# A change to a kernel

A Trainium2 kernel in raw Bass. Each change is traced through the code before it is run; then its result is given, and at the end why.

## The inputs

From the reference program:

~~~python
kernel_name = 'mk_prb_d1_jaxref_r4_ea4e85'
~~~

The reference program's inputs, by name, type and shape:

~~~text
L0_attn_x: float32 [16, 512, 256]
L0_attn_wq: float32 [256, 8, 128]
L0_attn_wk: float32 [256, 8, 128]
L0_attn_wv: float32 [256, 8, 128]
L0_attn_wo: float32 [8, 128, 256]
L0_ffn_k0: bool [512, 1024]
L0_ffn_k1: bool [1024, 1024]
L0_ffn_k2: bool [1024, 256]
L0_ffn_s0: float32 []
L0_ffn_s1: float32 []
L0_ffn_s2: float32 []
~~~

## The kernel

This version passes the check below.

~~~python
from contextlib import ExitStack
import concourse.bass as bass
from concourse import mybir
F32 = mybir.dt.float32
F16 = mybir.dt.float16
I32 = mybir.dt.int32
U8 = mybir.dt.uint8
ALU = mybir.AluOpType
ACT = mybir.ActivationFunctionType
AX = mybir.AxisListType
NB = 16
T = 512
M = 256
H = 8
G = NB * H
EPS = 1e-5
HI, LO = 0, 1
WIDTH = [128 * (i + 1) for i in range(4)]
S_OFF = {3: 0, 2: 512, 0: 896, 1: 1024}
S_FILLS = [(3,), (2, 0), (1,)]
SQUARE = {3: (0, 0, 4), 2: (0, 1, 4), 1: (1, 0, 2), 0: (1, 1, 2)}
SQ_AT = [0, 2048]
SQ_SIZE = [1024, 512]
PV_RUNS = [(0, 0, 2, 4), (1, 0, 2, 4), (2, 0, 2, 4), (3, 0, 3, 4), (0, 1, 0, 2), (1, 1, 1, 2)]
ORING = 10
TRING = 3
FIRST = 2
LAST = ((-1, range(0, 5)), (0, range(5, 7)), (1, range(7, 8)))
DELAY = dict(hi=0, lo=10, swap=2, straight=8, crossed=8, qhi=22, qhi_w=11, qlo=32, bias=0, exp=10, exp_i=0,
             inv=22, high=24, high_i=5, low=38, low_i=3, turned=42, x_hi=40, x_lo=50, x_turned=61)
class Queue:
    def __init__(self, sem):
        self.items, self.sem, self.count, self.seen = [], sem, 0, {}
    def wait(self, *events):
        for sem, value in events:
            if self.seen.get(id(sem), 0) < value:
                self.seen[id(sem)] = value
                self.items.append(lambda e, s=sem, v=value: e.wait_ge(s, v))
    def put(self, make, signal=True):
        if not signal:
            self.items.append(make)
            return None
        self.count += 1
        self.items.append(lambda e: make(e).then_inc(self.sem, 1))
        return (self.sem, self.count)
    def dma(self, make, sem, value):
        self.items.append(lambda e: make(e).then_inc(sem, 16))
        return (sem, value)
    def play(self, e):
        for item in self.items:
            item(e)
def block_kernel(nc, x, wq, wk, wv, wo, k0, k1, k2, s3, cosT, sinT, out):
    ctx = ExitStack()
    with ctx:
        def sb(name, shape, dt=F32):
            return ctx.enter_context(nc.sbuf_tensor(name, shape, dt))
        def sem(name):
            return ctx.enter_context(nc.semaphore(name))
        W = {n: sb("w" + n, [128, 2, 2048], F16) for n in "qkvo"}
        W0 = sb("w0", [128, 2, 1024], F16)
        W1 = sb("w1", [128, 8, 1024], F16)
        W2 = sb("w2", [128, 8, 256], F16)
        COS = sb("cos", [128, T])
        SIN = sb("sin", [128, T])
        MASK = sb("mask", [128, T])
        ID = sb("ident", [128, 128])
        X = sb("xnat", [128, 2, 4, M])
        XP = sb("xp", [128, 2, 4, M], F16)
        XT = sb("xT", [128, 2, 2, 4, 2, 128], F16)
        QK = sb("qk", [128, 2, 4, T], F16)
        TA = sb("ta", [128, TRING, T])
        TB = sb("tb", [128, TRING, T])
        V = sb("v", [128, 2, 4, 1024], F16)
        O = sb("o", [128, ORING, 2, T], F16)
        P = sb("p", [128, 2, 1280])
        PH = sb("ph", [128, 2, 3072], F16)
        PT = sb("pt", [128, 2, 24, 128], F16)
        H0 = sb("h0", [128, 2, 8, T], F16)
        H1 = sb("h1", [128, 2, 8, T], F16)
        BN = sb("bn", [128, 2, 4, 6])
        MV = sb("mv", [128, 2, 4, 2])
        VE = sb("ve", [128, 2, 4])
        RS = sb("rs", [128, 2, 4])
        HALF = sb("half", [128, 4])
        MX = sb("mx", [128, 4, 4])
        NM = sb("nm", [128, 4, 4])
        SM = sb("sm", [128, 4, 4])
        RI = sb("ri", [128, 4, 4])
        RK = sb("rk", [128, 4, 4])
        S3 = sb("s3", [128, 3])
        DG = sb("dg", [128, 4])
        AR = sb("ar", [128, 4])
        P2 = sb("p2", [128, 4])
        KN = sb("kn", [128, 4])
        SG = sb("sg", [128, 8])
        SC = sb("sc", [128, 8])
        AM = P[:, 1, 0:256].rearrange("p (i n) -> p i n", i=2)
        ONES = P[:, 1, 256:384]
        BANK = [ctx.enter_context(nc.psum_tensor(f"bank{i}", [128, 512], F32)) for i in range(8)]
        def xn(b):
            if b == 0:
                return XP[:].rearrange("p s t m -> p (s t m)").bitcast(F32).rearrange("p (t m) -> p t m", t=4)
            return XT[:, b % 2].rearrange("p s t c n -> p (s t c n)").bitcast(F32).rearrange("p (t m) -> p t m", t=4)
        stage = {
            "q": V[:, 0].rearrange("p a b -> p (a b)").bitcast(F32),
            "k": V[:, 1].rearrange("p a b -> p (a b)").bitcast(F32),
            "v": PH[:].rearrange("p r n -> p (r n)")[:, 0:4096].bitcast(F32),
            "o": O[:, 4:8].rearrange("p a b c -> p (a b c)").bitcast(F32),
        }
        stage3 = {n: v.rearrange("p (c n) -> p c n", c=1 if n == "o" else 2) for n, v in stage.items()}
        K1S = O[:, 0:4].rearrange("p a b c -> p (a b c)").bitcast(U8)
        K0S = O[:, 4:6].rearrange("p a b c -> p (a b c)").bitcast(U8)
        K2S = O[:, 8:9].rearrange("p a b c -> p (a b c)").bitcast(U8)
        pe, dve, act, pool = (Queue(sem("s_" + n)) for n in ("pe", "dve", "act", "pool"))
        sp = Queue(None)
        s_w = {n: sem("s_w" + n) for n in "qkvo"}
        s_k = [sem(f"s_k{i}") for i in range(3)]
        s_cos, s_sin, s_s3 = sem("s_cos"), sem("s_sin"), sem("s_s3")
        s_xt = sem("s_xt")
        s_x = [sem("s_x0"), sem("s_x1")]
        s_first = sem("s_first")
        s_pt = [sem("s_pt0"), sem("s_pt1")]
        s_out = [[sem(f"s_out{i}{f}") for f in range(2)] for i in range(2)]
        done = {}
        def x_load(b):
            if b >= 2:
                for f in range(2):
                    sp.wait(done["out", b - 2, f])
            src = x[b].rearrange("(t p) m -> p t m", p=128)
            done["x", b] = sp.dma(lambda e: e.dma_start(X[:, b % 2], src), s_x[b % 2], 16 * (b // 2 + 1))
        def w_load(n, src):
            done["w_in", n] = sp.dma(lambda e: e.dma_start(stage3[n] if n != "o" else stage[n].rearrange("p (h m) -> p h m", h=H), src),
                                     s_w[n], 16)
        def k_load(i, dst, src):
            done["k_in", i] = sp.dma(lambda e: e.dma_start(
                dst.bitcast(I32).rearrange("p (c n) -> p c n", c=src.shape[0] // 128),
                src.rearrange("(c p) n -> p c n", p=128)), s_k[i], 16)
        first = x[0].rearrange("(t p) m -> p t m", p=128)
        done["x_first"] = sp.dma(lambda e: e.dma_start(X[:, 0, 0:2], first[:, 0:2]), s_first, 16)
        done["x", 0] = sp.dma(lambda e: e.dma_start(X[:, 0, 2:4], first[:, 2:4]), s_x[0], 16)
        done["s3"] = sp.dma(lambda e: e.dma_start(S3[:], s3), s_s3, 16)
        k_load(0, K0S, k0)
        k_load(1, K1S, k1)
        w_load("q", wq.rearrange("(c p) h d -> p c (h d)", p=128))
        w_load("k", wk.rearrange("(c p) h d -> p c (h d)", p=128))
        done["cos"] = sp.dma(lambda e: e.dma_start(COS[:], cosT), s_cos, 16)
        done["sin"] = sp.dma(lambda e: e.dma_start(SIN[:], sinT), s_sin, 16)
        k_load(2, K2S, k2)
        w_load("v", wv.rearrange("(c p) h d -> p c (h d)", p=128))
        x_load(1)
        def last_load():
            sp.wait(done["k0_diff", 0], done["k0_diff", 1])
            w_load("o", wo.rearrange("h d m -> d h m"))
        c = pool.put(lambda e: e.memset(ID[:], 0.0))
        m = pool.put(lambda e: e.memset(MASK[:], 0.0))
        done["am_zero"] = pool.put(lambda e: e.memset(AM, 0.0))
        done["ones"] = pool.put(lambda e: e.memset(ONES, 1.0))
        done["half"] = pool.put(lambda e: e.memset(HALF[:], -0.5))
        pool.wait(c)
        done["ident"] = pool.put(lambda e: e.affine_select(
            out=ID[:], in_=ID[:], compare_op=ALU.not_equal, fill=1.0, base=0,
            pattern=[[-1, 128]], channel_multiplier=1))
        pool.wait(m)
        done["mask"] = pool.put(lambda e: e.affine_select(
            out=MASK[:, 384:512], in_=MASK[:, 384:512], compare_op=ALU.is_ge, fill=-1e30, base=0,
            pattern=[[-1, 128]], channel_multiplier=1))
        def pads():
            pool.wait(done["W", "v", 0], done["W", "v", 1])
            for r in range(2):
                for i in (2, 0):
                    for s in (HI, LO):
                        q, row, n = SQUARE[i]
                        a = SQ_AT[q] + s * SQ_SIZE[q] + row * n * 128 + WIDTH[i]
                        done["pad"] = pool.put(lambda e, r=r, a=a: e.memset(PH[:, r, a:a + 128], 0.0))
        def norm(b):
            r = b % 2
            if b == 0:
                dve.wait(done["x_first"])
            else:
                dve.wait(done["x", b])
            for t in range(4):
                if b == 0 and t == 2:
                    dve.wait(done["x", b])
                bn = dve.put(lambda e, t=t: e.bn_stats(BN[:, r, t, :], X[:, r, t, :]))
            dve.wait(bn)
            for t in range(4):
                mv = dve.put(lambda e, t=t: e.bn_aggr(MV[:, r, t, :], BN[:, r, t, :]))
            dve.wait(mv)
            ve = dve.put(lambda e: e.tensor_scalar(VE[:, r, :], MV[:, r, :, 1], EPS, 2.0 ** -12, ALU.add, ALU.mult))
            pool.wait(ve, done["half"])
            done["rstd", b] = pool.put(lambda e: e.tensor_tensor(RS[:, r, :], VE[:, r, :], HALF[:], ALU.pow))
        def norm_apply(b):
            r = b % 2
            dve.wait(done["rstd", b])
            if b >= 2:
                dve.wait(done["qk", 8 * b - 9, 1], done["v", b - 2, 1, 3], done["l0", b - 2, 7])
            for t in range(4):
                done["xn", b] = done["xn", b, t] = dve.put(lambda e, t=t: e.tensor_scalar(
                    xn(b)[:, t, :], X[:, r, t, :], MV[:, r, t, 0:1], RS[:, r, t:t + 1], ALU.subtract, ALU.mult))
        def largest(i, n):
            dve.wait(done["w_in", n], done["am_zero"])
            done["largest", i] = dve.put(lambda e: e.tensor_reduce(AM[:, i // 2, i % 2:i % 2 + 1], stage3[n], AX.XY, ALU.max,
                                                                   apply_absolute_value=True))
        def turn_largest(i):
            pe.wait(done["largest", i], done["largest", i + 1], done["am_zero"], done["ident"])
            f = Fill(("am", i))
            f.mm((0, 128), AM[:, i // 2], ID[:], True, True)
            f.end([("am_max", i)])
            dve.wait(done[f.key])
            done["am_max", i] = dve.put(lambda e: e.tensor_reduce(AR[:, i:i + 1], f.ps[:, 0:128], AX.X, ALU.max))
        def powers(i, least):
            dve.wait(done["am_max", i])
            a = dve.put(lambda e: e.tensor_scalar(AR[:, i:i + 1], AR[:, i:i + 1], least, None, ALU.max))
            dve.wait(a)
            a = dve.put(lambda e: e.tensor_scalar(AR[:, i + 1:i + 2].bitcast(I32), AR[:, i:i + 1].bitcast(I32),
                                                  0x7F800000, None, ALU.bitwise_and))
            dve.wait(a)
            a = dve.put(lambda e: e.tensor_scalar(DG[:, i:i + 2], ID[:, 0:2], AR[:, i + 1:i + 2], 2.0 ** -6,
                                                  ALU.mult, ALU.mult))
            pe.wait(a, done["ones"])
            f = Fill(("p2", i))
            f.mm((0, 2), ONES, DG[:, i:i + 2], True, True)
            f.end([("KN", i)])
            dve.wait(done[f.key])
            a = dve.put(lambda e: e.tensor_scalar(P2[:, i:i + 2], f.ps[:, 0:2], 1.0, None, ALU.mult))
            dve.wait(a)
            done["KN", i] = dve.put(lambda e: e.reciprocal(KN[:, i:i + 2], P2[:, i:i + 2]))
        def split_w(n, i, part, parts):
            c = 1 if n == "o" else 2
            w = 2048 // c // parts
            src = stage3[n][:, :, part * w:part * w + w]
            dst = [W[n][:, s, :].rearrange("p (c n) -> p c n", c=c)[:, :, part * w:part * w + w] for s in (HI, LO)]
            act.wait(done["KN", i - i % 2], done["w_in", n])
            hi = act.put(lambda e: e.activation(dst[HI], src, ACT.Copy, scale=KN[:, i:i + 1]))
            dve.wait(hi)
            done["W", n, part] = dve.put(lambda e: e.scalar_tensor_tensor(
                dst[LO], src, KN[:, i:i + 1], dst[HI], ALU.mult, ALU.subtract))
        def signs():
            dve.wait(done["s3"])
            a = dve.put(lambda e: e.tensor_scalar(SG[:, 0:3], S3[:], 0.0, None, ALU.is_ge))
            dve.wait(a)
            done["signs"] = dve.put(lambda e: e.tensor_scalar(SG[:, 0:3], SG[:, 0:3], 2.0, -1.0, ALU.mult, ALU.add))
        def ffn_scales():
            dve.wait(done["signs"])
            dve.put(lambda e: e.tensor_scalar(SG[:, 3:4], SG[:, 1:2], 2.0 ** -8, None, ALU.mult))
            dve.put(lambda e: e.tensor_scalar(SG[:, 4:5], SG[:, 1:2], -2.0 ** -9, None, ALU.mult))
            a = dve.put(lambda e: e.tensor_tensor(SC[:, 2:4], S3[:, 0:2], SG[:, 0:2], ALU.mult))
            done["k1_signs"] = a
            dve.wait(a)
            a = dve.put(lambda e: e.tensor_scalar(SC[:, 4:5], SC[:, 2:3], SC[:, 3:4], 64.0, ALU.mult, ALU.mult))
            dve.wait(a)
            done["ffn_scale"] = dve.put(lambda e: e.tensor_scalar(SC[:, 5:6], SC[:, 4:5], S3[:, 2:3], None, ALU.mult))
        def halves(v, half):
            return v.rearrange("p (c n) -> p c n", c=2)[:, :, half * 512:half * 512 + 512]
        def subtract_k0(half):
            dve.wait(done["k_in", 0])
            done["k0_diff", half] = dve.put(lambda e: e.tensor_tensor(
                W0[:, :, half * 512:half * 512 + 512], halves(K0S[:, 0:2048], half), halves(K0S[:, 2048:4096], half),
                ALU.subtract))
        def sign_k0(half):
            act.wait(done["k0_diff", half], done["signs"])
            w0 = W0[:, :, half * 512:half * 512 + 512]
            done["W0", half] = act.put(lambda e: e.activation(w0, w0, ACT.Copy, scale=SG[:, 0:1]))
        def convert_k1(q, first, last):
            q.wait(done["k1_signs"], done["k_in", 1])
            for n in range(first, last):
                src = K1S[:, n * 1024:(n + 1) * 1024]
                if q is pool:
                    done["W1", n] = q.put(lambda e, n=n, src=src: e.tensor_scalar(
                        W1[:, n, :], src, SG[:, 3:4], SG[:, 4:5], ALU.mult, ALU.add))
                else:
                    done["W1", n] = q.put(lambda e, n=n, src=src: e.activation(
                        W1[:, n, :], src, ACT.Identity, scale=SG[:, 3:4], bias=SG[:, 4:5]))
        def convert_k2():
            pool.wait(done["k_in", 2])
            done["W2"] = pool.put(lambda e: e.tensor_scalar(
                W2[:].rearrange("p c n -> p (c n)"), K2S[:, 0:2048], 2.0, -1.0, ALU.mult, ALU.add))
        fills = [0]
        users = [[] for _ in range(8)]
        clock = [0.0]
        later = []
        def at(delay, fn):
            later.append((clock[0] + delay, fn))
            later.sort(key=lambda item: item[0])
        def run_due():
            while later and later[0][0] <= clock[0]:
                later.pop(0)[1]()
        def need(key):
            while key not in done:
                later.pop(0)[1]()
            return done[key]
        class Fill:
            def __init__(self, key):
                self.bank = fills[0] % 8
                fills[0] += 1
                self.ps = BANK[self.bank]
                for k in users[self.bank]:
                    pe.wait(need(k))
                self.key, self.todo = key, []
            def mm(self, cols, lhsT, rhs, start, stop):
                self.todo.append(lambda e: e.matmul(self.ps[:, cols[0]:cols[1]], lhsT, rhs, start=start, stop=stop))
                clock[0] += max(cols[1] - cols[0], 128) / 512
            def turn(self, cols, src):
                self.todo.append(lambda e: e.transpose(self.ps[:, cols[0]:cols[1]], src, ID[:]))
                clock[0] += 0.4
            def wait(self, *events):
                self.todo.append(events)
            def begin(self, count=None):
                for make in self.todo[:count]:
                    if isinstance(make, tuple):
                        pe.wait(*make)
                    else:
                        pe.put(make, signal=False)
                self.todo = self.todo[count:] if count else []
            def end(self, read_by):
                self.begin(-1)
                done[self.key] = pe.put(self.todo[-1])
                users[self.bank] = read_by
            def group(self, cols, pairs):
                for n, (l, r) in enumerate(pairs):
                    self.mm(cols, l, r, n == 0, n == len(pairs) - 1)
        def split(f, hi_out, lo_out, hi_key, lo_key, scale=1.0, relu=False, free=(), cols=(0, 512)):
            src = f.ps[:, cols[0]:cols[1]]
            if len(hi_out.shape) == 3:
                src = src.rearrange("p (t n) -> p t n", n=hi_out.shape[2])
            def hi():
                act.wait(done[f.key], *[need(k) for k in free])
                func = ACT.Relu if relu else ACT.Copy
                done[hi_key] = act.put(lambda e: e.activation(hi_out, src, func, scale=scale))
            def lo():
                dve.wait(done[hi_key])
                if relu:
                    done[lo_key] = dve.put(lambda e: e.scalar_tensor_tensor(lo_out, src, 0.0, hi_out, ALU.max,
                                                                            ALU.subtract))
                else:
                    done[lo_key] = dve.put(lambda e: e.scalar_tensor_tensor(lo_out, src, scale, hi_out, ALU.mult,
                                                                            ALU.subtract))
            at(DELAY["hi"], hi)
            at(DELAY["lo"], lo)
        def three(a, b):
            return [(a(HI), b(HI)), (a(HI), b(LO)), (a(LO), b(HI))]
        def first_T():
            pe.wait(done["ident"])
            fs = [Fill(("T", c)) for c in range(2)]
            for t in range(4):
                pe.wait(done["xn", 0, t])
                for c, f in enumerate(fs):
                    f.turn((t * 128, t * 128 + 128), xn(0)[:, t, c * 128:c * 128 + 128])
                    if t < 3:
                        f.begin()
                    else:
                        f.end([("xT", 0, c)])
            for c, f in enumerate(fs):
                split(f, XT[:, 0, HI, :, c, :], XT[:, 0, LO, :, c, :], ("xT_hi", c), ("xT", 0, c))
        def norm_T(b):
            def hi():
                act.wait(done["xn", b])
                act.wait(done["xT", b - 1, 0] if b >= 2 else done["T", 1])
                done["xp", b, HI] = act.put(lambda e: e.activation(XP[:, HI], xn(b), ACT.Copy))
            def lo():
                dve.wait(done["xp", b, HI])
                done["xp", b, LO] = dve.put(lambda e: e.tensor_tensor(XP[:, LO], xn(b), XP[:, HI], ALU.subtract))
            def turned():
                sp.wait(done["xp", b, LO])
                done["xT", b, 0] = done["xT", b, 1] = sp.dma(lambda e: e.dma_start_transpose(
                    XT[:, b % 2].rearrange("p s t c n -> p (s t c) n"), XP[:].rearrange("p s t m -> p (s t m)")),
                    s_xt, 16 * b)
            at(DELAY["x_hi"], hi)
            at(DELAY["x_lo"], lo)
            at(DELAY["x_turned"], turned)
        def qk(g, w):
            b, h = divmod(g, H)
            n = 2 * g + w
            name = "qk"[w]
            pe.wait(need(("W", name, h // 2)), need(("xT", b, 0)), need(("xT", b, 1)))
            f = Fill(("qk", g, w))
            pairs = []
            for c in range(2):
                pairs += three(lambda s: W[name][:, s, c * 1024 + h * 128:c * 1024 + h * 128 + 128],
                               lambda s: XT[:, b % 2, s, :, c, :])
            f.group((0, 512), pairs)
            f.end([("rot_a", n)])
            r = n % TRING
            ta, tb = TA[:, r, :], TB[:, r, :]
            hi, lo = QK[:, g % 2, 2 * w, :], QK[:, g % 2, 2 * w + 1, :]
            def swap():
                act.wait(done[f.key])
                if n >= TRING:
                    act.wait(need(("rot", n - TRING)))
                act.put(lambda e: e.activation(TB[0:64, r, :], f.ps[64:128, :], ACT.Copy))
                done["swap", n] = act.put(lambda e: e.activation(TB[64:128, r, :], f.ps[0:64, :], ACT.Copy))
            def straight():
                dve.wait(done["swap", n], done["cos"])
                if n >= TRING:
                    dve.wait(need(("qk_hi", n - TRING)), need(("qk_lo", n - TRING)))
                done["rot_a", n] = dve.put(lambda e: e.tensor_tensor(ta, f.ps[:, :], COS[:], ALU.mult))
            def crossed():
                pool.wait(done["swap", n], done["sin"])
                a = pool.put(lambda e: e.tensor_tensor(tb, tb, SIN[:], ALU.mult))
                pool.wait(a, need(("rot_a", n)))
                done["rot", n] = pool.put(lambda e: e.tensor_tensor(ta, ta, tb, ALU.add))
            def hi_part():
                act.wait(need(("rot", n)))
                if g >= 2:
                    act.wait(need(("S", g - 2, 2)))
                done["qk_hi", n] = act.put(lambda e: e.activation(hi, ta, ACT.Copy))
            def lo_part():
                dve.wait(need(("qk_hi", n)))
                done["qk_lo", n] = dve.put(lambda e: e.tensor_tensor(lo, ta, hi, ALU.subtract))
            at(DELAY["swap"], swap)
            at(DELAY["straight"], straight)
            at(DELAY["crossed"] + 0.1, crossed)
            at(DELAY["qhi"] + DELAY["qhi_w"] * w, hi_part)
            at(DELAY["qlo"] + DELAY["qhi_w"] * w, lo_part)
        def scores(g):
            r = g % 2
            pe.wait(*[need(("qk_lo", 2 * g + w)) for w in range(2)])
            for u, tiles in enumerate(S_FILLS):
                f = Fill(("S", g, u))
                at_col = 0
                spans = []
                for i in tiles:
                    w = WIDTH[i]
                    f.group((at_col, at_col + w),
                            three(lambda s: QK[:, r, s, i * 128:i * 128 + 128], lambda s: QK[:, r, 2 + s, 0:w]))
                    spans.append((i, at_col))
                    at_col += w
                f.end([("max", g, tiles[-1])])
                def maxes(f=f, spans=spans):
                    dve.wait(done[f.key], done["mask"])
                    if g >= 2:
                        dve.wait(need(("P_lo", g - 2, 0)))
                    else:
                        dve.wait(need(("KN", 2)))
                    for i, a in spans:
                        w = WIDTH[i]
                        done["max", g, i] = dve.put(lambda e, i=i, a=a, w=w: e.tensor_tensor_reduce(
                            out=P[:, r, S_OFF[i]:S_OFF[i] + w], in0=f.ps[:, a:a + w], in1=MASK[:, 512 - w:512],
                            scale=1.0, scalar=-3.0e38, op0=ALU.add, op1=ALU.max,
                            accum_out=MX[:, g % 4, i:i + 1]))
                at(0, maxes)
            def bias():
                dve.wait(need(("max", g, 1)))
                done["bias", g] = dve.put(lambda e: e.tensor_scalar(NM[:, g % 4, :], MX[:, g % 4, :], SC[:, 1:2], None,
                                                                    ALU.mult))
            def exp_of(i):
                act.wait(need(("bias", g)))
                v = P[:, r, S_OFF[i]:S_OFF[i] + WIDTH[i]]
                done["exp", g, i] = act.put(lambda e: e.activation(
                    v, v, ACT.Exp, bias=NM[:, g % 4, i:i + 1], scale=SC[:, 0:1], accum_out=SM[:, g % 4, i:i + 1]))
            def inverse():
                dve.wait(need(("exp", g, 0)))
                done["inv", g] = dve.put(lambda e: e.reciprocal(RI[:, g % 4, :], SM[:, g % 4, :]))
                dve.wait(done["inv", g])
                done["inv_k", g] = dve.put(lambda e: e.tensor_scalar(RK[:, g % 4, :], RI[:, g % 4, :], 4096.0, None,
                                                                     ALU.mult))
            def high(i):
                pool.wait(need(("inv_k", g)))
                if g < 2:
                    pool.wait(done["W", "v", 0], done["W", "v", 1])
                if g >= 2:
                    pool.wait(need(("pt", g - 2)))
                v = P[:, r, S_OFF[i]:S_OFF[i] + WIDTH[i]]
                done["P_hi", g, i] = pool.put(lambda e: e.tensor_scalar(
                    part(r, i, HI), v, RI[:, g % 4, i:i + 1], 4096.0, ALU.mult, ALU.mult))
            def low(i):
                dve.wait(need(("P_hi", g, i)))
                v = P[:, r, S_OFF[i]:S_OFF[i] + WIDTH[i]]
                done["P_lo", g, i] = dve.put(lambda e: e.scalar_tensor_tensor(
                    part(r, i, LO), v, RK[:, g % 4, i:i + 1], part(r, i, HI), ALU.mult, ALU.subtract))
            def turned():
                sp.wait(need(("P_lo", g, 0)), done["pad"])
                if g >= 2:
                    sp.wait(need(("PV", g - 2)))
                for q in range(2):
                    a, n = SQ_AT[q], 2 * SQ_SIZE[q]
                    done["pt", g] = sp.dma(lambda e, a=a, n=n: e.dma_start_transpose(
                        PT[:, r, a // 128:(a + n) // 128, :], PH[:, r, a:a + n]), s_pt[r], 32 * (g // 2 + 1))
            at(DELAY["bias"], bias)
            at(DELAY["inv"], inverse)
            for n, i in enumerate((3, 2, 1, 0)):
                at(DELAY["exp"] + n * DELAY["exp_i"], lambda i=i: exp_of(i))
                at(DELAY["high"] + n * DELAY["high_i"], lambda i=i: high(i))
                at(DELAY["low"] + n * DELAY["low_i"], lambda i=i: low(i))
            at(DELAY["turned"], turned)
        def part(r, i, s):
            q, row, n = SQUARE[i]
            a = SQ_AT[q] + s * SQ_SIZE[q] + row * n * 128
            return PH[:, r, a:a + WIDTH[i]]
        def staged(s):
            if s < 4:
                return [("W1", k) for k in range(8)]
            return [("W", "o", p) for p in range(2)] if s < 8 else ["W2"]
        def values(g):
            b, h = divmod(g, H)
            r = g % 2
            pe.wait(need(("pt", g)))
            pe.wait(*[need(("vp", b, h // 4, t, LO)) for t in range(4)])
            f = Fill(("PV", g))
            for n, (j, q, i0, i1) in enumerate(PV_RUNS):
                keys = 4 if q == 0 else 2
                base = SQ_AT[q] // 128
                def turned(s):
                    at_ = [base + s * SQ_SIZE[q] // 128 + SQUARE[i][1] * keys + j for i in range(i0, i1)]
                    if len(at_) == 1:
                        return PT[:, r, at_[0], :]
                    return PT[:, r, at_[0]:(at_[1] - 1 if at_[1] else None):-keys, :]
                for m, (l, v) in enumerate(three(lambda s: V[:, s, j, h * 128:h * 128 + 128], turned)):
                    f.mm((128 * i0, 128 * i1), l, v, n == 0 and m == 0, n == 5 and m == 2)
            s = g % ORING
            f.end([("o", g, LO)])
            free = [("proj", (g - ORING) // H, 1)] if g >= ORING else staged(s)
            split(f, O[:, s, HI, :], O[:, s, LO, :], ("o", g, HI), ("o", g, LO), scale=2.0 ** -12, free=free)
        def v_proj(b, grp, t):
            pe.wait(need(("W", "v", grp)), need(("xT", b, 0)), need(("xT", b, 1)))
            f = Fill(("v", b, grp, t))
            pairs = []
            for c in range(2):
                pairs += three(lambda s: XT[:, b % 2, s, t, c, :],
                               lambda s: W["v"][:, s, c * 1024 + grp * 512:c * 1024 + grp * 512 + 512])
            f.group((0, 512), pairs)
            f.end([("vp", b, grp, t, LO)])
            free = [("PV", 8 * (b - 1) + 4 * grp + 3)] if b else [("W", n, p) for n in "qk" for p in range(4)]
            split(f, V[:, HI, t, grp * 512:grp * 512 + 512], V[:, LO, t, grp * 512:grp * 512 + 512],
                  ("vp", b, grp, t, HI), ("vp", b, grp, t, LO), scale=2.0 ** -6, free=free)
        def layer0(b, n):
            pe.wait(done["W0", n // 4])
            f = Fill(("l0", b, n))
            for c in range(2):
                f.wait(need(("xT", b, c)))
                for s in (HI, LO):
                    f.mm((0, 512), W0[:, c, n * 128:n * 128 + 128], XT[:, b % 2, s, :, c, :], c + s == 0, c + s == 2)
            f.end([("h0", b, n, LO)])
            free = [("l1", b - 1, 7)] if b else []
            split(f, H0[:, HI, n, :], H0[:, LO, n, :], ("h0", b, n, HI), ("h0", b, n, LO), relu=True, free=free)
        def layer1(b, n):
            f = Fill(("l1", b, n))
            for k in range(8):
                f.wait(done["W1", k], need(("h0", b, k, LO)))
                for s in (HI, LO):
                    f.mm((0, 512), W1[:, k, n * 128:n * 128 + 128], H0[:, s, k, :], k + s == 0, k + s == 8)
            f.end([("h1", b, n, LO)])
            free = [("l2", b - 1, 1)] if b else []
            split(f, H1[:, HI, n, :], H1[:, LO, n, :], ("h1", b, n, HI), ("h1", b, n, LO), relu=True, free=free)
        def layer2(b, u):
            pe.wait(done["W2"], *[need(("h1", b, k, LO)) for k in range(8)])
            f = Fill(("l2", b, u))
            for t in range(2):
                q = (2 * u + t) * 128
                f.group((256 * t, 256 * t + 256), [(H1[:, s, k, q:q + 128], W2[:, k, :]) for k in range(8)
                                                   for s in (HI, LO)])
            f.end([("ffn", b, u)])
            v = X[:, b % 2, 2 * u:2 * u + 2, :].rearrange("p t m -> p (t m)")
            def add():
                dve.wait(done[f.key], done["ffn_scale"])
                done["ffn", b, u] = dve.put(lambda e: e.scalar_tensor_tensor(v, f.ps[:, :], FS, v, ALU.mult, ALU.add))
            at(0, add)
        def proj_mm(f, b, q, cols, heads):
            for h in heads:
                s = (8 * b + h) % ORING
                f.wait(need(("o", 8 * b + h, LO)))
                for n, (l, r) in enumerate(three(lambda part: O[:, s, part, q * 128:q * 128 + 128],
                                                 lambda part: W["o"][:, part, h * 256:h * 256 + 256])):
                    f.mm(cols, l, r, h == 0 and n == 0, h == H - 1 and n == 2)
        def finish(f, b, q, width, key):
            n = width // 256
            v = X[:, b % 2, q:q + n, :].rearrange("p t m -> p (t m)")
            dve.wait(done[f.key], need(("ffn", b, q // 2)), done["attn_scale"])
            done[key] = dve.put(lambda e: e.scalar_tensor_tensor(v, f.ps[:, 0:width], AS, v, ALU.mult, ALU.add))
        def send(b, u):
            dst = out[b, 256 * u:256 * u + 256, :].rearrange("(t p) m -> p t m", p=128)
            done["out", b, u] = sp.dma(lambda e: e.dma_start(dst, X[:, b % 2, 2 * u:2 * u + 2, :]),
                                       s_out[b % 2][u], 16 * (b // 2 + 1))
        def proj(b, u):
            pe.wait(*[need(("W", "o", p)) for p in range(2)])
            f = Fill(("proj", b, u))
            for t in range(2):
                proj_mm(f, b, 2 * u + t, (256 * t, 256 * t + 256), range(H))
            f.end([("sum", b, u)])
            def add():
                finish(f, b, 2 * u, 512, ("sum", b, u))
                sp.wait(done["sum", b, u])
                send(b, u)
                if u == 1 and b + 2 < NB:
                    at(20, lambda: x_load(b + 2))
            at(0, add)
        last_fills = []
        def proj_last(heads):
            b = NB - 1
            if not last_fills:
                last_fills.extend(Fill(("proj", b, q)) for q in range(4))
            for q, f in enumerate(last_fills):
                proj_mm(f, b, q, (0, 256), heads)
                if heads[-1] < H - 1:
                    f.begin()
                    continue
                f.end([("sum", b, q)])
                finish(f, b, q, 256, ("sum", b, q))
                if q % 2:
                    sp.wait(done["sum", b, q])
                    send(b, q // 2)
        FS, AS = SC[:, 5:6], SC[:, 6:7]
        fillers = {}
        def add_filler(slot, order, job):
            fillers.setdefault(slot, []).append((order, job))
        for b in range(NB):
            z = 8 * b
            last = b == NB - 1
            if b:
                for n in range(8):
                    add_filler((z if b > 1 else 4) - 2 + n // 4, n % 4, lambda n=n, b=b: layer0(b, n))
                for t, (slot, order) in enumerate(((-2, 4), (0, 0), (0, 2), (0, 3))):
                    add_filler(z + slot, order, lambda b=b, t=t: v_proj(b, 0, t))
            else:
                for t in range(4):
                    add_filler(0, 4, lambda t=t: v_proj(0, 0, t))
            for n, slot in enumerate((0, 1, 2, 3, 4, 4, 5, 5)):
                if last:
                    slot = (0, 1, 2, 3, 4, 5, 5, 6)[n]
                elif b == 0:
                    if n < FIRST:
                        continue
                    slot = (-2, -2, -2, -2, -1, 0, 1, 1)[n]
                elif b == 1:
                    slot = (-3, -3, -2, -1, -1, 3, 4, 5)[n]
                add_filler(z + slot, 1 if n < 5 else 3, lambda b=b, n=n: layer1(b, n))
            for t, (slot, order) in enumerate(((3, 0), (3, 2), (3, 3), (4, 2))):
                add_filler(z + slot, order, lambda b=b, t=t: v_proj(b, 1, t))
            for k in range(2):
                add_filler(z + (7 if last else 6 + k if b else 2 + 2 * k), 5, lambda b=b, k=k: layer2(b, k))
                if not last:
                    add_filler(z + 9 + k, 2, lambda b=b, k=k: proj(b, k))
        for slot, heads in LAST:
            add_filler(G + slot, 4, lambda heads=heads: proj_last(heads))
        def normal(b):
            norm(b)
            at(20, lambda: norm_apply(b))
            norm_T(b)
        act.wait(done["half"])
        act.put(lambda e: e.activation(MV[:, 1, 0, 0:1], HALF[:, 0:1], ACT.Copy))
        norm(0)
        signs()
        ffn_scales()
        subtract_k0(0)
        sign_k0(0)
        norm_apply(0)
        subtract_k0(1)
        last_load()
        first_T()
        while later:
            later.pop(0)[1]()
        sign_k0(1)
        pool.wait(done["xn", 0])
        convert_k1(pool, 0, 5)
        convert_k1(act, 5, 8)
        largest(0, "q")
        largest(1, "k")
        for n in range(8):
            layer0(0, n)
            run_due()
        turn_largest(0)
        layer1(0, 0)
        run_due()
        powers(0, 2.0 ** -10)
        split_w("q", 0, 0, 4)
        split_w("k", 1, 0, 4)
        a = dve.put(lambda e: e.tensor_scalar(SC[:, 0:1], P2[:, 0:1], P2[:, 1:2], 2.0 ** -7, ALU.mult, ALU.mult))
        dve.wait(a)
        done["scale"] = dve.put(lambda e: e.tensor_scalar(SC[:, 1:2], SC[:, 0:1], -1.0, None, ALU.mult))
        layer1(0, 1)
        run_due()
        for g in range(-2, G + 2):
            jobs = [job for _, job in sorted(fillers.get(g, []), key=lambda item: item[0])]
            third = [jobs[k * len(jobs) // 3:(k + 1) * len(jobs) // 3] for k in range(3)]
            if g + 2 < G:
                for w in range(2):
                    qk(g + 2, w)
                    run_due()
                    if g == -1 and w == 0:
                        powers(2, 2.0 ** -30)
                        for p in range(2):
                            split_w("v", 2, p, 2)
                        pads()
            if g == -1:
                normal(1)
            if g == -2:
                convert_k2()
                at(3, lambda: largest(2, "v"))
                at(9, lambda: largest(3, "o"))
            if g == -1:
                split_w("q", 0, 1, 4)
                split_w("k", 1, 1, 4)
                for p in (2, 3):
                    at(3 + 12 * (p - 2), lambda p=p: split_w("q", 0, p, 4))
                    at(3 + 12 * (p - 2), lambda p=p: split_w("k", 1, p, 4))
            if g == 0:
                at(30, lambda: split_w("o", 3, 0, 2))
            if g == 2:
                split_w("o", 3, 1, 2)
                done["attn_scale"] = dve.put(lambda e: e.tensor_scalar(SC[:, 6:7], P2[:, 2:3], P2[:, 3:4], None,
                                                                       ALU.mult))
            for job in third[0]:
                job()
                run_due()
            if 0 <= g + 1 < G:
                scores(g + 1)
                run_due()
            for job in third[1]:
                job()
                run_due()
            if 0 <= g - 1 < G:
                values(g - 1)
                run_due()
            for job in third[2]:
                job()
                run_due()
            if g == -2:
                turn_largest(2)
            if g > 3 and g % 8 == 3 and g // 8 + 1 < NB:
                normal(g // 8 + 1)
        while later:
            later.pop(0)[1]()
        for b in (NB - 2, NB - 1):
            for u in range(2):
                sp.wait(done["out", b, u])
        block = ctx.enter_context(nc.Block())
        @block.sync
        def _(e):
            sp.play(e)
        @block.gpsimd
        def _(e):
            pool.play(e)
        @block.scalar
        def _(e):
            act.play(e)
        @block.vector
        def _(e):
            dve.play(e)
        @block.tensor
        def _(e):
            pe.play(e)
def kernel(L0_attn_x, L0_attn_wq, L0_attn_wk, L0_attn_wv, L0_attn_wo, L0_ffn_k0, L0_ffn_k1, L0_ffn_k2,
           L0_ffn_s0, L0_ffn_s1, L0_ffn_s2):
    import numpy as np
    import concourse.bacc as bacc
    from concourse.bass_utils import run_bass_kernel_spmd
    scales = [np.broadcast_to(np.asarray(s).reshape(1, 1), (128, 1)) for s in (L0_ffn_s0, L0_ffn_s1, L0_ffn_s2)]
    freqs = np.power(10000.0, -(np.arange(64, dtype=np.float32) / np.float32(64)).astype(np.float64))
    radians = freqs.astype(np.float32)[:, None] * np.arange(T, dtype=np.float32)[None, :]
    cos, sin = np.cos(radians.astype(np.float64)), np.sin(radians.astype(np.float64))
    arrays = {
        "x": L0_attn_x, "wq": L0_attn_wq, "wk": L0_attn_wk, "wv": L0_attn_wv, "wo": L0_attn_wo,
        "k0": np.ascontiguousarray(L0_ffn_k0).view(np.int32), "k1": np.ascontiguousarray(L0_ffn_k1).view(np.int32),
        "k2": np.ascontiguousarray(L0_ffn_k2).view(np.int32), "s3": np.concatenate(scales, axis=1),
        "cosT": (np.concatenate([cos, cos]).astype(np.float32) * np.float32(2.0 ** -6)),
        "sinT": (np.concatenate([-sin, sin]).astype(np.float32) * np.float32(2.0 ** -6)),
    }
    nc = bacc.Bacc("TRN2", target_bir_lowering=False, num_devices=1)
    maps, args = {}, []
    for name, a in arrays.items():
        a = np.ascontiguousarray(a)
        maps["in_" + name] = a
        args.append(nc.dram_tensor("in_" + name, a.shape, mybir.dt.from_np(a.dtype), kind="ExternalInput").ap())
    args.append(nc.dram_tensor("out_0", (NB, T, M), F32, kind="ExternalOutput").ap())
    block_kernel(nc, *args)
    r = run_bass_kernel_spmd(nc, [maps], core_ids=[0])
    return r.results[0]["out_0"]
~~~

## The check

Each version is built for the chip and then run in the instruction-level simulator with its race detector on. The run must end, and the outputs must be finite and agree with the reference within bounds. A version can fail by a data race, a semaphore race, a deadlock, NaN or inf, wrong values, a read of memory that it has not written, or a refusal by the build. The simulator fills memory that was never written with NaN and refuses most reads of bytes that still belong to an earlier tile. The race detector takes semaphore waits and drains, with what follows from them, as order. Queue order serves between TensorE's matmuls and transposes, except in the row-tile case below; on another engine it does not order a compute instruction's write after an earlier compute instruction's read, whatever the distance. It also counts as data races, when nothing orders them, two engines on one PSUM bank and 32-partition quadrant, reads included; two matmuls from different row tiles of one tiling mode into one bank and quadrant; and two Pool instructions in which different Q7 cores both read or both write the same 16 partitions, the cores being counted from each operand's start partition. A wait on an engine's compute instruction covers its earlier compute instructions. Most reads of SBUF or PSUM bytes last written under another tensor's name are refused, padding included.

## Change 1, to the kernel above

~~~diff
--- before.py
+++ after.py
@@ -5,6 +5,7 @@
 F16 = mybir.dt.float16
 I32 = mybir.dt.int32
 U8 = mybir.dt.uint8
+F8 = mybir.dt.float8e5
 ALU = mybir.AluOpType
 ACT = mybir.ActivationFunctionType
 AX = mybir.AxisListType
@@ -57,9 +58,10 @@
         def sem(name):
             return ctx.enter_context(nc.semaphore(name))
         W = {n: sb("w" + n, [128, 2, 2048], F16) for n in "qkvo"}
-        W0 = sb("w0", [128, 2, 1024], F16)
-        W1 = sb("w1", [128, 8, 1024], F16)
-        W2 = sb("w2", [128, 8, 256], F16)
+        W0 = sb("w0", [128, 2, 1024], F8)
+        W1 = sb("w1", [128, 8, 1024], F8)
+        SS = sb("ss", [128, 1024], F8)
+        W2 = sb("w2", [128, 8, 256], F8)
         COS = sb("cos", [128, T])
         SIN = sb("sin", [128, T])
         MASK = sb("mask", [128, T])
@@ -256,25 +258,28 @@
             dve.wait(done["k_in", 0])
             done["k0_diff", half] = dve.put(lambda e: e.tensor_tensor(
                 W0[:, :, half * 512:half * 512 + 512], halves(K0S[:, 0:2048], half), halves(K0S[:, 2048:4096], half),
-                ALU.subtract))
+                ALU.subtract, saturate=False))
         def sign_k0(half):
             act.wait(done["k0_diff", half], done["signs"])
             w0 = W0[:, :, half * 512:half * 512 + 512]
-            done["W0", half] = act.put(lambda e: e.activation(w0, w0, ACT.Copy, scale=SG[:, 0:1]))
+            done["W0", half] = act.put(lambda e: e.activation(w0, w0, ACT.Copy, scale=SG[:, 0:1], saturate=False))
         def convert_k1(q, first, last):
             q.wait(done["k1_signs"], done["k_in", 1])
             for n in range(first, last):
                 src = K1S[:, n * 1024:(n + 1) * 1024]
-                if q is pool:
+                if q is dve:
                     done["W1", n] = q.put(lambda e, n=n, src=src: e.tensor_scalar(
-                        W1[:, n, :], src, SG[:, 3:4], SG[:, 4:5], ALU.mult, ALU.add))
+                        W1[:, n, :], src, SG[:, 3:4], SG[:, 4:5], ALU.mult, ALU.add, saturate=False))
                 else:
                     done["W1", n] = q.put(lambda e, n=n, src=src: e.activation(
-                        W1[:, n, :], src, ACT.Identity, scale=SG[:, 3:4], bias=SG[:, 4:5]))
+                        W1[:, n, :], src, ACT.Identity, scale=SG[:, 3:4], bias=SG[:, 4:5], saturate=False))
         def convert_k2():
-            pool.wait(done["k_in", 2])
-            done["W2"] = pool.put(lambda e: e.tensor_scalar(
-                W2[:].rearrange("p c n -> p (c n)"), K2S[:, 0:2048], 2.0, -1.0, ALU.mult, ALU.add))
+            dve.wait(done["k_in", 2])
+            done["W2"] = dve.put(lambda e: e.tensor_scalar(
+                W2[:].rearrange("p c n -> p (c n)"), K2S[:, 0:2048], 2.0, -1.0, ALU.mult, ALU.add, saturate=False))
+            pool.wait(done["W2"],*[done["W1",i] for i in range(8)])
+            a=pool.put(lambda e: e.tensor_tensor(SS[:,512:1024],W1[:,0,0:512],W1[:,1,0:512],ALU.add,saturate=False))
+            a=act.put(lambda e: e.activation(SS[:,0:512],W1[:,0,0:512],ACT.Copy, saturate=False))
         fills = [0]
         users = [[] for _ in range(8)]
         clock = [0.0]
@@ -651,7 +656,7 @@
             later.pop(0)[1]()
         sign_k0(1)
         pool.wait(done["xn", 0])
-        convert_k1(pool, 0, 5)
+        convert_k1(dve, 0, 5)
         convert_k1(act, 5, 8)
         largest(0, "q")
         largest(1, "k")
~~~

### Trace

1. The hunks in order.
 - `F8 = mybir.dt.float8e5` adds a dtype name.
 - `W0`, `W1` and `W2` go from F16 to F8, and a new `SS` [128, 1024] F8 is allocated.
 - `subtract_k0` and `sign_k0` gain `saturate=False`.
 - `convert_k1` branches on `q is dve`, and both arms gain `saturate=False`.
 - `convert_k2` moves from Pool to DVE. It adds a Pool `tensor_tensor` from `W1[:,0]`, `W1[:,1]` into `SS[:,512:1024]` and an ACT copy from `W1[:,0]` into `SS[:,0:512]`.
 - The call `convert_k1(pool, 0, 5)` becomes `convert_k1(dve, 0, 5)`.

2. Space. W0 shrinks from 4096 to 2048 bytes per partition, W1 from 16384 to 8192 and W2 from 4096 to 2048. SS adds 1024. The net is 11264 bytes less, so no overflow can come from this.

3. Are the stored values exact in a 2-mantissa-bit format? `convert_k2` computes 2k-1, and `convert_k1` computes k·2^-8·sign - 2^-9·sign. Both are the maps of a 0/1 byte to plus or minus one unit. W2 is then ±1 and W1 is ±2^-9, a power of two and well above the smallest normal of e5 (2^-14). W0 is the difference of two 0/1 bytes, in {-1, 0, 1}. `sign_k0` multiplies it by ±1 in place. All of these are exact. The input values are not printed, but `L0_ffn_k0`, `L0_ffn_k1` and `L0_ffn_k2` are listed as bool, so their bytes are 0/1. No value comes near overflow, so `saturate=False` changes no number.

4. Are the operands legal? `layer0` and `layer1` pass an F8 `lhsT` with an F16 `rhs`. `layer2` passes F16 `H1` as `lhsT` and F8 `W2` as `rhs`. The Trainium skill's TensorE page says fp8 without DoubleRow runs at bf16 speed, and its DoubleRow restriction to fp8e4/fp8e5 is not engaged. It does not say that an fp8 operand may not meet an fp16 one. Neither side is fp32. A refusal here is not shown by any line, and some doubt remains.

5. The DVE form is `tensor_scalar(W1[:, n, :], src, SG[:, 3:4], SG[:, 4:5], ...)`. Its two pointer scalars are both F32, which meets the skill's rule on the Vector engine that two [P, 1] scalars share a dtype. The input is U8, the output is F8, and all start at partition 0. The Pool add reads and writes SBUF only, so the PSUM ban does not apply. Whether every builder accepts `saturate` is not visible. The keyword is used on `tensor_tensor`, `tensor_scalar` and `activation`, and its signature is left out.

6. Do the moved DVE reads have their sources ready? `convert_k1` issues `q.wait(done["k1_signs"], done["k_in", 1])`. `k1_signs` is the third put of `ffn_scales`, after the writes of `SG[:, 3:4]` and `SG[:, 4:5]`, and a wait on it covers both. The wait was already placed by `ffn_scales`, so `seen` elides it, but the earlier wait still stands ahead in the DVE queue. `k_in 1` is a DMA at its full 16. For n = 0, 2 and 4 the source is bytes 0, 2048 and 4096 of K1S, and n = 4 ends at 5120. ACT takes n = 5 to 7, up to 8192. K1S is `O[:, 0:4]`, which is 4·2·512·2 = 8192 bytes, so every slice fits.

7. `convert_k2` on DVE waits `done["k_in", 2]` and reads 2048 bytes of `O[:, 8:9]`, exactly one slot. Who overwrites these staging bytes? `values` frees slots 0 to 3 with all eight W1 keys, and slot 8 with `"W2"`. Those keys are now DVE events for W1 0 to 4 and for W2, and `split` makes ACT wait on them. The DVE low half waits on the ACT high half. The write after the read is covered by those waits. Slots 4 to 7 are unaffected by the move.

8. Who orders the readers of W1 and W2? `layer1` has `f.wait(done["W1", k], ...)` and `layer2` has `pe.wait(done["W2"], ...)`. Each takes the (semaphore, value) pair from `put`, so the change of engine follows through. W1 5 to 7 remain ACT events.

9. The Pool add: `pool.wait(done["W2"],*[done["W1",i] for i in range(8)])` precedes it. All eight entries exist by g = -2. W1 rows 0 and 1 are complete, and the sums are ±2^-8 or 0. The write goes to `SS[:,512:1024]`, touched by nobody else. All its operands start at partition 0, so each Q7 core stays on its own partitions.

10. The suspicious line is the ACT copy, which has no wait of its own: `a=act.put(lambda e: e.activation(SS[:,0:512],W1[:,0,0:512],ACT.Copy, saturate=False))`. W1[:,0] is now written by DVE. Is there any earlier ACT wait on a DVE event after that write? Before the main loop `split_w("q", 0, 0, 4)` puts `act.wait(done["KN", i - i % 2], done["w_in", n])` in the ACT queue. `done["KN", 0]` is the `reciprocal` in `powers(0, ...)`. That is enqueued on DVE after `convert_k1(dve, 0, 5)` and after `largest`. The wait carries a higher s_dve value, and a wait on an engine's compute instruction covers its earlier compute instructions. The read is ordered. The destination 0:512 is disjoint from Pool's half, and SS is never read.

11. Which waits left with the removed Pool work? Pool no longer waits for `k_in 1` and `k_in 2`, nor for `k1_signs` by that route. It no longer reads K1S, K2S or SG, so none is missed. Did anyone rely on a Pool W1 event to cover the early memsets? `first_T` waits `ident`, `largest` waits `am_zero`, `powers` waits `ones` for PE, and `maxes` waits `mask`. The DVE read of `ID[:, 0:2]` in `powers` follows `am_max`, whose PE fill waited on `ident`. No order is lost.

12. Can queues wait in a circle? Every wait uses an event, an entry of `done` or a pair just returned by `put`, that exists when the wait is enqueued, so it names an instruction enqueued earlier. The new Pool wait names DVE W2, enqueued just before it, and W1 events from before the loop. DVE's W2 needs only a DMA already issued on SP. The graph stays acyclic. Counts on `s_dve`, `s_act` and `s_pool` come from `put`, with one incrementing engine each, so no semaphore mix-up arises.

13. `sign_k0` in place: ACT waits `k0_diff` and `signs`, then PE waits `W0`. The dtype is F8 on both sides. `last_load` still waits on both `k0_diff` halves before O[4:8] is refilled. Nothing changes there.

14. Weighing. No race, deadlock, lost initialisation or rounding fault is found. The riskiest new access is the ACT read of `W1[:,0,0:512]`, and it is closed by `act.wait(done["KN", i - i % 2], ...)`. What remains is a possible build refusal over the `saturate` keyword or the mixed fp8/fp16 matmul, and no printed line supports either one. The forecast is a pass.

Verdict before the run: it passes the check (chance of passing: 77 in 100).

### Result

The version passed the check.

## Why change 1 passed

A near version failed with a data race:

~~~text
RaceCondition: Single-core race (core 0)
WRITE(ss) without proper synchronization with prior op WRITE(ss) which is Activation instruction #23, but this WRITE is only synchronized with Activation instructions through #20.
Prior Instruction I-2872 : ACT Activation out=[dt.float8e5@ss_set:[[1024, 128], [1, 1024]]] in=[dt.float8e5@w1_set:[[8192, 128], [1, 1024]], 0, 1, 0] func=ActivationFunctionType.Copy  update:S[s_act]++1
Current Instruction I-740 :  PL TensorTensor wait:S[s_act]>=8 out=[dt.float8e5@ss_set+512:[[1024, 128], [1, 512]]] in=[dt.float8e5@w1_set:[[8192, 128], [1, 512]], dt.float8e5@w1_set+1024:[[8192, 128], [1, 512]]] op=AluOpType.add  update:S[s_pool]++1
~~~

From that version to this one:

~~~diff
--- before.py
+++ after.py
@@ -280,5 +280,5 @@
             pool.wait(done["W2"],*[done["W1",i] for i in range(8)])
             a=pool.put(lambda e: e.tensor_tensor(SS[:,512:1024],W1[:,0,0:512],W1[:,1,0:512],ALU.add,saturate=False))
-            a=act.put(lambda e: e.activation(SS[:],W1[:,0,:],ACT.Copy, saturate=False))
+            a=act.put(lambda e: e.activation(SS[:,0:512],W1[:,0,0:512],ACT.Copy, saturate=False))
         fills = [0]
         users = [[] for _ in range(8)]
~~~

The added scratch writes could most easily collide: Pool and ACT both write `SS`, and neither waits for the other. Pool's wait names W1 events, W2 on DVE and ACT's W1 rows 5 to 7. ACT's copy is enqueued after Pool's add and has no wait on it.

The passing code avoids the need for order: Pool writes `SS[:,512:1024]` and ACT writes `SS[:,0:512]`. In the near version ACT wrote `SS[:]` from `W1[:,0,:]`. The message shows that 1024-column write against Pool's write at `ss_set+512`, with Pool synchronized with ACT only through #20 while the copy is #23. Only that ACT line differs.

ACT's read of W1 row 0, now written by DVE, is ordered by the earlier `act.wait(done["KN", i - i % 2], done["w_in", n])`. KN comes after `convert_k1(dve, 0, 5)` on DVE, and a wait covers the engine's earlier instructions. The PE readers use `f.wait(done["W1", k], ...)` and `pe.wait(done["W2"], ...)`, which carry the new DVE events. The deciding rule, from the message and the check: overlapping writes by two engines need synchronization; compute writes by two engines to disjoint SBUF bytes do not.

The trace in hindsight. The forecast was right. Step 10 decided it: it ordered the W1 read through KN and noted that the destination "is disjoint from Pool's half", the very property the near version lost. The recounts agree: 11264 bytes saved, K1S slices ending at 8192, W1 units of 2^-9. Steps 4 and 5 left open the fp8 with fp16 matmul and the `saturate` keyword; the pass settles that the build accepts both. Step 3 rested on the bool inputs being 0/1 bytes; the pass agrees with that for the inputs tested. A run on the chip itself: not run.

To carry over. When two engines write parts of one new scratch tensor with no wait between them, compare the exact column ranges. When a producer moves to another engine, find the wait that orders each of its readers, including those with no wait of their own.
